# A change to a kernel

A Trainium2 kernel in raw Bass. Each change is traced through the code before it is run; then its result is given, and at the end why.

## The inputs

From the reference program:

~~~python
kernel_name = 'mk_macaron_d1_jaxref_r4_7f045b'
~~~

The reference program's inputs, by name, type and shape:

~~~text
L0_attn_hidden: float32 [8, 1024, 256]
L0_attn_Wk: float32 [64, 256]
L0_attn_Wv: float32 [64, 256]
L0_attn_Wq: float32 [64, 256]
L0_attn_Wo: float32 [256, 64]
L0_attn_ckw: float32 [64, 4]
L0_attn_ckb: float32 [64]
L0_attn_cvw: float32 [64, 4]
L0_attn_cvb: float32 [64]
L0_attn_cqw: float32 [64, 4]
L0_attn_cqb: float32 [64]
L0_attn_mW1: float32 [64, 64]
L0_attn_mW2: float32 [64, 64]
L0_attn_aW: float32 [64, 256]
L0_attn_ab: float32 [64]
L0_attn_eW: float32 [64, 256]
L0_attn_eb: float32 [64]
L0_attn_tW: float32 [64, 256]
L0_attn_tb: float32 [64]
L0_attn_norm_g: float32 [256]
L0_attn_gW: float32 [256, 256]
L0_attn_gb: float32 [256]
L0_ffn_gate_w: float32 [256, 8]
L0_ffn_w1: float32 [8, 256, 1024]
L0_ffn_w2: float32 [8, 1024, 256]
~~~

## The kernel

This version passes the check below. Parts that the changes do not touch are left out, as marked.

~~~python
from contextlib import ExitStack
import concourse.bass as bass
from concourse import mybir
F32 = mybir.dt.float32
F32R = mybir.dt.float32r
BF16 = mybir.dt.bfloat16
I32 = mybir.dt.int32
ALU = mybir.AluOpType
ACT = mybir.ActivationFunctionType
AX = mybir.AxisListType
P = 128
B, S, H = 8, 1024, 256
D = 64
CH = 128
# ... lines 15 to 20 left out
ST = SLOTS // P
PAIRS = E // 2
# ... lines 23 to 50 left out
class Router:
    def __init__(self, nc, sems, ctx, ps, t, name, tiles, blocks):
        def sb(n, shape, dt=F32):
            return ctx.enter_context(nc.sbuf_tensor(f"{name}_{n}", shape, dt))
# ... lines 55 to 84 left out
    def slots(self, dve, q, lg, last=False):
# ... lines 86 to 129 left out
    def hots(self, dve, q):
        v, t, n = self.nc.vector, self.t, self.tiles
        hot, rows, pairs, shape = self.col_hot, self.row_hot, n // 2, [P, n // 2, ST, 2]
# ... lines 133 to 147 left out
        for lo, hi in self.pieces:
            g, part = slice(lo, hi), [P, hi - lo, P, 2]
            v.tensor_tensor(rows[:, g, :, :], bc(row[:, g, :, :], part), bc(two.unsqueeze(1), part),
# ... lines 151 to 174 left out
        last = self.nc.tensor.matmul(tot, self.t["ones_bf"][:], hot, start=True, stop=True)
# ... lines 176 to 184 left out
    def tabulate(self, pe, q):
# ... lines 186 to 189 left out
        for m in range(n):
            for i, (lo, _) in enumerate(self.pieces):
# ... lines 192 to 197 left out
def route(nc, sems, ctx, ps, t, name, weights, rows_stored):
    router = Router(nc, sems, ctx, ps, t, name, NT, 1)
    with nc.Block() as block:
        @block.sync
        def _(sp):
# ... lines 203 to 206 left out
        def _(act):
# ... lines 208 to 211 left out
        def _(dve):
# ... lines 213 to 216 left out
        def _(pe):
# ... lines 218 to 221 left out
class Weights:
    UNITS = ("up", 0), ("up", 1), ("down", 0), ("down", 1)
    def __init__(self, nc, ctx, sems, t, name, rows_dram, passes_before):
        def sb(n, unit, dt):
            shape = [P, KH, F] if unit[0] == "up" else [P, KF, H]
            return ctx.enter_context(nc.sbuf_tensor(f"{name}_{n}_{unit[0]}{unit[1]}", shape, dt))
        self.nc, self.t, self.rows_dram, self.passes_before = nc, t, rows_dram, passes_before
        self.rows = t["rows"]
# ... lines 230 to 240 left out
    def gather(self, g):
        for i in range(PT):
            j = g * PT + i
            self.nc.gpsimd.indirect_dma_start(self.rows[:, j, :], None, self.rows_dram,
# ... lines 245 to 262 left out
def experts(nc, sems, ctx, ps, t, name, weights, result_dram, x_copy=None, copied=None, later=None, spent=None,
            gathers_made=False):
    def sem(n):
        return sems[n]
    def sb(n, shape, dt=F32):
        return ctx.enter_context(nc.sbuf_tensor(f"{name}_{n}", shape, dt))
    UP, DOWN = Weights.UNITS[0:2], Weights.UNITS[2:4]
    rows, gathered, before = weights.rows, weights.gathered, weights.passes_before * PAIRS
# ... lines 271 to 318 left out
    with nc.Block() as block:
        @block.sync
        def _(sp):
# ... lines 322 to 345 left out
        def _(pool):
# ... lines 347 to 351 left out
            def scatter(g):
                for n, i in enumerate(ORDER):
                    j = g * PT + i
                    pool.wait_ge(y_read, PT * g + n + 1)
                    nc.gpsimd.indirect_dma_start(result_dram,
                                                 bass.IndirectOffsetOnAxis(t["scatter_index"][:, j:j + 1], 0),
                                                 rows[:, j, :], None,
# ... lines 359 to 382 left out
        def _(dve):
            v = nc.vector
            def norm_tiles(g, tiles):
                for i in tiles:
                    dve.wait_ge(gathered[i], 16 * (before + g + 1))
                    v.bn_stats(stats[:, i, :], rows[:, bass.ds(g * PT + i, 1), :].rearrange("p o h -> p (o h)")
# ... lines 389 to 398 left out
            def normalise_tiles(g, tiles, nth):
                dve.wait_ge(rstd_done, nth + 1)
                for i in tiles:
                    v.tensor_scalar(normed[:, i, :], rows[:, bass.ds(g * PT + i, 1), :].rearrange("p o h -> p (o h)"),
# ... lines 403 to 445 left out
            def finish(g, n):
                tile = ORDER[n]
                dve.wait_ge(y_done, PT * g + n + 1)
                r = rows[:, bass.ds(g * PT + tile, 1), :].rearrange("p o h -> p (o h)")
# ... lines 450 to 522 left out
        def _(act):
# ... lines 524 to 601 left out
        def _(pe):
            mm = nc.tensor.matmul
            def passes(dst, high_l, low_l, high_r, low_r, start, stop):
                mm(dst, high_l, high_r, start=start, stop=False)
                mm(dst, high_l, low_r, start=False, stop=False)
                return mm(dst, low_l, high_r, start=False, stop=stop)
            def logits(g, first):
# ... lines 609 to 611 left out
                for k in range(KH):
                    for j in range(PT - 1):
                        mm(ps[j * GATE_COLS:(j + 1) * GATE_COLS, 5, 0:P], t["gate_c"][:, k, :],
                           normedT[:, k, j * P:(j + 1) * P], start=(k == 0), stop=(k == KH - 1))
                for k in range(KH):
                    last = mm(ps[:, 5, 2 * P:2 * P + E], normedT[:, k, (PT - 1) * P:PT * P], t["gate_c"][:, k, 0:E],
# ... lines 618 to 635 left out
            def first_up():
# ... lines 637 to 640 left out
                for k in range(KH):
                    mm(dst, high[:, k, m], normedT_high[:, k, n], start=(k == 0), stop=False)
                    mm(dst, low[:, k, m], normedT_high[:, k, n], start=False, stop=False)
                pe.wait_ge(turned_split, TURNS - 1)
                for k in range(KH):
                    last = mm(dst, high[:, k, m], normedT_low[:, k, n], start=False, stop=(k == KH - 1))
# ... lines 647 to 665 left out
            def middle(g):
# ... lines 667 to 670 left out
                for f in range(KF):
                    for i in range(2):
                        last = mm(ps[i * D:(i + 1) * D, 6, 0:H], shared[i][:, f, :], weights.raw[DOWN[i]][:, f, :],
# ... lines 674 to 704 left out
            for f in range(10):
                mm(ps[:, 7, :], weights.high[UP[0]][:, 0, 0:P], weights.high[UP[0]][:, 0, 0:512], start=True, stop=True)
# ... lines 707 to 712 left out
def first_route(nc, sems, moe, ctx, ps, t, xT_dram, weights, x_copy, x_copied):
    def sem(n):
        return sems[n]
# ... lines 716 to 731 left out
    with nc.Block() as block:
        @block.sync
        def _(sp):
# ... lines 735 to 745 left out
        def _(act):
# ... lines 747 to 755 left out
        def _(pool):
# ... lines 757 to 759 left out
        def _(dve):
# ... lines 761 to 782 left out
        def _(pe):
            mm = nc.tensor.matmul
            def products(i):
# ... lines 786 to 789 left out
                for k in range(KH):
                    for j in range(4):
                        last = mm(ps[j * WIDE:(j + 1) * WIDE, i % 2, 0:2 * P].rearrange("p (h c) -> p h c", h=2),
# ... lines 793 to 801 left out
            for k in range(KH):
                last = mm(ps[:, 3, 0:E], stage[:, 3, :], t["gate_w"][:, k, :], start=(k == 0), stop=(k == KH - 1))
# ... lines 804 to 817 left out
class AttentionInputs:
    def __init__(self, nc, ctx, sems, t, d):
# ... lines 820 to 833 left out
        self.state = start[:, 0:3 * D * B].rearrange("p (b n) -> p b n", b=B)
        self.norm_g = start[:, 3 * D * B:3 * D * B + H]
        self.x_norm, self.x_res = (t["rows"][:, i * B:(i + 1) * B, :] for i in range(2))
# ... lines 837 to 846 left out
        for n, own, other in (slice(0, B // 2), slice(0, D), slice(D, P)), (slice(B // 2, B), slice(D, P), slice(0, D)):
            self.loads += [
                (self.state[own, n, 0:D], d["w2T"][:, n, :]), (self.state[own, n, D:2 * D], d["w1T"][:, n, :]),
                (self.state[own, n, 2 * D:3 * D], d["w2T"][:, n, :]), (self.read_w[own, n, 0:D], d["w2T"][:, n, :]),
                (self.read_w[other, n, 0:D], d["minus_i"][:, n, :])]
# ... lines 852 to 868 left out
def memory_attention(nc, sems, moe, ctx, ps, t, x_dram, out_dram, given):
    def sem(n):
        return sems[n]
# ... lines 872 to 875 left out
    HALF = B // 2
# ... lines 877 to 882 left out
    UPPER, LOWER = slice(0, D), slice(D, P)
    SIDES = (slice(0, HALF), UPPER, LOWER), (slice(HALF, B), LOWER, UPPER)
    IN_TURN = [(h * HALF + b, SIDES[h][1]) for b in range(HALF) for h in range(2)]
# ... lines 886 to 890 left out
    raw_kv, raw_q = sb("raw_kv", [P, B, TAPS - 1 + CH]), sb("raw_q", [P, B, TAPS - 1 + CH])
    keep, eta = sb("keep", [P, B, CH]), sb("eta", [P, B, CH])
    mom = sb("mom", [P, B, CH])
    sig_ae = mom[:].rearrange("p b n -> p (b n)")
    carry = sb("carry", [P, B, CH])
    theta_log = sb("theta_log", [P, B, D])
    theta_sum = sb("theta_sum", [P, B])
    lead, idents = sb("lead", [P, B, CH]), sb("idents", [P, B, CH])
    Q, QAB = given.lent[0:2]
    KV = given.lent[2:4]
    P1, M, AB = sb("P1", [P, B, CH]), sb("M", [P, B, CH]), sb("AB", [P, B, CH])
    spare = sb("spare", [P, 1])
    KM, MIX = sb("KM", [P, B, 2, D]), sb("MIX", [P, B, P])
    GATES, ENDS = two("GATES", [P, B, H + D]), two("ENDS", [P, B, 2])
    THETA, KNORM = two("THETA", [P, B]), two("KNORM", [P, B])
    state, read_w = [given.state, sb("state1", [P, B, 3 * D])], given.read_w
    bend, hid, slope = sb("bend", [P, B, D]), sb("hid", [P, B, D]), sb("slope", [P, B, D])
    hid_m = sb("hid_m", [P, B, 2, D])
    squares = sb("squares", [P, 3, B, D])
    dpre, grad_w1, grad_w2 = sb("dpre", [P, B, D]), sb("grad_w1", [P, B, D]), sb("grad_w2", [P, B, D])
    k_sq, first_k_sq = dpre, grad_w1
    nsum = sb("nsum", [P, 3, B])
    n1, n2, n3, n4, n5, factor = (sb(f"n{i}", [P, B]) for i in range(6))
    hid2, hid2_ab = (sb(n, [P, B, CH]) for n in ("hid2", "hid2_ab"))
    P2 = hid2
    retrieved = sb("retrieved", [P, HALF, CH])
    o_sq = squares[:].rearrange("p a b n -> p (a b n)")[:, 0:HALF * H].rearrange("p (b n) -> p b n", n=H)
    o_sum, o_mean, o_rs = sb("o_sum", [P, B]), sb("o_mean", [P, B]), sb("o_rs", [P, B])
    x2T = given.x2T
    along = sb("along", [P, 2, P])
    unread = sb("unread", [P, 1])
    consts, folded, rounded = sem("consts"), sem("folded"), sem("rounded")
    x_loaded, x_loaded_late = sem("x_loaded"), sem("x_loaded_late")
    stats_done, moments_done, rstd_done, x_normed = sem("stats_done"), sem("moments_done"), sem("rstd_done"), sem("x_normed")
    var_done, n_clipped, powered = sem("var_done"), sem("n_clipped"), sem("powered")
    x_turned, x_turned_copied, x_turned_split = sem("x_turned"), sem("x_turned_copied"), sem("x_turned_split")
    kv_made, kv_copied, q_made, q_copied = sem("kv_made"), sem("kv_copied"), sem("q_made"), sem("q_copied")
    shift_ready = sem("shift_ready")
    kv_conv, q_conv, halo_kv, halo_q = sem("kv_conv"), sem("q_conv"), sem("halo_kv"), sem("halo_q")
    ae_made, ae_sig, rates_made, keep_ready, eta_ready = (sem(n) for n in ("ae_made", "ae_sig", "rates_made", "keep_ready", "eta_ready"))
    mom_ready, carry_ready, m_ready, ab_ready, ends_ready = (sem(n) for n in ("mom_ready", "carry_ready", "m_ready", "ab_ready", "ends_ready"))
    qab_ready, mix_ready = sem("qab_ready"), sem("mix_ready")
    gate_made, gate_read = sem("gate_made"), sem("gate_read")
    t_abs, t_exp, t_ln, t_soft, t_sum, theta_ready = (sem(n) for n in ("t_abs", "t_exp", "t_ln", "t_soft", "t_sum", "theta_ready"))
    k_turned, k_squared, km_ready, knorm_ready = (sem(n) for n in ("k_turned", "k_squared", "km_ready", "knorm_ready"))
    qk_made, p1_ready = sem("qk_made"), sem("p1_ready")
    pre_made, bend_ready, hid_ready, tmp_ready, slope_ready = (sem(n) for n in ("pre_made", "bend_ready", "hid_ready", "tmp_ready", "slope_ready"))
    hid_turned, hid_turned_copied, hid_m_ready = sem("hid_turned"), sem("hid_turned_copied"), sem("hid_m_ready")
    res_made, dpre_ready, squared, nsum_ready, small = (sem(n) for n in ("res_made", "dpre_ready", "squared", "nsum_ready", "small"))
    grad_w1_ready, grad_w2_ready = sem("grad_w1_ready"), sem("grad_w2_ready")
    pre2_made, hid2_ready, hid2_ab_ready = (sem(n) for n in ("pre2_made", "hid2_ready", "hid2_ab_ready"))
    hh_made, p2_ready, ret_made, ret_copied = (sem(n) for n in ("hh_made", "p2_ready", "ret_made", "ret_copied"))
    state_made, state_copied, state_turned, w2_copied, gram_made, gram_copied = (
        sem(n) for n in ("state_made", "state_copied", "state_turned", "w2_copied", "gram_made", "gram_copied"))
    o_made, o_squared, o_meaned, o_rs_ready, gated_ready = (sem(n) for n in ("o_made", "o_squared", "o_meaned", "o_rs_ready", "gated_ready"))
    res_loaded, x2_ready, x2_stored, x2_turned, x2_turned_copied = (
        sem(n) for n in ("res_loaded", "x2_ready", "x2_stored", "x2_turned", "x2_turned_copied"))
    lg_made, lg_along, lg_turned, lg_read = sem("lg_made"), sem("lg_along"), sem("lg_turned"), sem("lg_read")
# ... lines 949 to 954 stand in the diff
    out_v = out_dram.rearrange("(b c t) h -> c t b h", b=B, t=CH)
    def step_of(a, c):
        return a[bass.ds(c, 1), :, :, :].rearrange("o t b h -> t (o b) h")
    loads = given.loads
    A, BB, C, DD = (ps[:, 2 * i:2 * i + 2, :] for i in range(4))
    def wide(pair):
        return pair.rearrange("p a (b n) -> p (a b) n", n=CH)
    FIRST_GATES = BB, A, DD, BB
    paired = DD[:, 0, :].rearrange("p (s n) -> p s n", n=CH)
    def pair_of(s):
        return [(slice(q * D, (q + 1) * D), s // 2 * HALF + 2 * q + s % 2) for q in range(2)]
    with nc.Block() as block:
        @block.sync
        def _(sp):
            def load_res(c):
                sp.dma_start(x_res[:], step_of(x_v, c)).then_inc(res_loaded, 16)
            def store(c):
                sp.dma_start(step_of(out_v, c), x_res[:]).then_inc(x2_stored, 16)
            load_res(0)
            for n, s in moe.items():
                if not n.startswith("pool_dma"):
                    sp.sem_clear(s)
            for c in range(NCH - 1):
                sp.wait_ge(x2_ready, 2 * c + 2)
                store(c)
                sp.wait_ge(x2_stored, 16 * c + 16)
                sp.wait_ge(x2_turned, 2 * c + 2)
                load_res(c + 1)
            sp.wait_ge(x2_ready, 2 * NCH - 1)
            sp.wait_ge(x2_late, 1)
            store(NCH - 1)
        @block.gpsimd
        def _(pool):
            g = nc.gpsimd
            def query_decay(c, very_first):
                pool.wait_ge(ab_ready, c + 1)
                pool.wait_ge(q_conv, TAPS * c + TAPS)
                if not very_first:
                    pool.wait_ge(pre2_made, c)
                g.tensor_tensor(QAB[:], Q[:], AB[:], ALU.mult).then_inc(qab_ready, 1)
            def mix(c, very_first):
                pool.wait_ge(ab_ready, c + 1)
                if not very_first:
                    pool.wait_ge(state_made, c)
                for n, own, other in SIDES:
                    g.tensor_tensor(MIX[:, n, own], bc(fold[:].unsqueeze(1), [P, HALF, D]),
                                    bc(AB[:, n, CH - 1:CH], [P, HALF, D]), ALU.mult)
                    g.tensor_tensor(MIX[:, n, other], bc((fold_low if own is UPPER else fold_high)[:].unsqueeze(1), [P, HALF, D]),
                                    bc(carry[:, n, CH - 1:CH], [P, HALF, D]), ALU.mult).then_inc(mix_ready, 1)
            def hidden(c, par, first):
                pool.wait_ge(ends_ready, c + 1)
                pool.wait_ge(hid_ready, c + 1)
                if not first:
                    pool.wait_ge(state_made, c)
                g.tensor_tensor(hid_m[:], bc(hid[:].unsqueeze(2), [P, B, 2, D]),
                                bc(ENDS[par][:].unsqueeze(3), [P, B, 2, D]), ALU.mult).then_inc(hid_m_ready, 1)
            def setup():
                for n, own, other in SIDES:
                    g.memset(carry[own, n, :], 0.0)
                    g.memset(state[0][other, n, :], 0.0).then_inc(folded, 1)
# ... lines 1015 to 1072 left out
        def _(dve):
# ... lines 1074 to 1112 left out
            def tap(c, lane, n):
# ... lines 1114 to 1120 left out
                for (m, _, _), w_m in zip(SIDES, w):
# ... lines 1122 to 1152 left out
            def carry_scans(c, first):
                if not first:
                    dve.wait_ge(mix_ready, 2 * c)
                for n, _, other in SIDES:
                    last = v.tensor_tensor_scan(run(carry[other, n, :]), run(eta[other, n, :]), run(lead[other, n, :]),
# ... lines 1158 to 1174 left out
            def ends(c, par, first):
# ... lines 1176 to 1178 left out
                for i, (n, _, _) in enumerate(SIDES):
# ... lines 1180 to 1186 left out
                    dve.wait_ge(gate_made, 4 * c + i + 1)
                    src = FIRST_GATES[i] if first_chunk else A if i % 2 else BB
                    v.tensor_tensor(GATES[par][:, 2 * i:2 * i + 2, :], src[:, :, 0:H + D],
                                    bc(b_gt[:].unsqueeze(1), [P, 2, H + D]), ALU.add).then_inc(gate_read, 1)
            def softplus(c, par):
                dve.wait_ge(t_ln, c + 1)
                v.scalar_tensor_tensor(theta_log[:], GATES[par][:, :, H:], 0.0, theta_log[:], ALU.max,
                                       ALU.add).then_inc(t_soft, 1)
            def thetas(c, par):
                dve.wait_ge(t_soft, c + 1)
                v.tensor_reduce(theta_sum[:], theta_log[:], AX.X, ALU.add).then_inc(t_sum, 1)
                dve.wait_ge(t_sum, c + 1)
                v.tensor_scalar(THETA[par][:], theta_sum[:], -0.1 * 0.2 / D, None, ALU.mult).then_inc(theta_ready, 1)
            def keys(c, par, first):
                dve.wait_ge(k_turned, c + 1)
                dve.wait_ge(ends_ready, c + 1)
                if not first:
                    dve.wait_ge(state_made, c)
                for n, own, _ in SIDES:
                    last = v.tensor_tensor(KM[:, n, :, :], bc(wide(BB)[:, n, own].unsqueeze(2), [P, HALF, 2, D]),
                                           bc(ENDS[par][:, n, :].unsqueeze(3), [P, HALF, 2, D]), ALU.mult)
                last.then_inc(km_ready, 1)
            def key_norms(c, par, sq=k_sq):
                dve.wait_ge(k_squared, c + 1)
                v.tensor_reduce(KNORM[par][:], sq[:], AX.X, ALU.add).then_inc(knorm_ready, 1)
            def scores(c):
                dve.wait_ge(qk_made, c + 1)
                v.tensor_tensor(P1[:], wide(A), M[:], ALU.mult).then_inc(p1_ready, 1)
            def slope_of(c):
                dve.wait_ge(hid_ready, c + 1)
                dve.wait_ge(bend_ready, c + 1)
                v.scalar_tensor_tensor(slope[:], hid[:], 1.0, bend[:], ALU.subtract, ALU.mult).then_inc(tmp_ready, 1)
                dve.wait_ge(tmp_ready, c + 1)
                v.scalar_tensor_tensor(slope[:], hid[:], 1.0, slope[:], ALU.add, ALU.subtract).then_inc(slope_ready, 1)
            def residual(c):
                dve.wait_ge(res_made, c + 1)
                dve.wait_ge(slope_ready, c + 1)
                v.scalar_tensor_tensor(dpre[:], wide(C)[:, :, D:P], 0.5, slope[:], ALU.mult, ALU.mult).then_inc(dpre_ready, 1)
            def gradient_norms(c, par):
                dve.wait_ge(squared, 3 * c + 3)
                v.tensor_reduce(nsum[:], squares[:], AX.X, ALU.add).then_inc(nsum_ready, 1)
                dve.wait_ge(nsum_ready, c + 1)
                dve.wait_ge(knorm_ready, c + 1)
                v.tensor_tensor(n1[:], nsum[:, 0, :], nsum[:, 1, :], ALU.mult).then_inc(small, 1)
                v.tensor_tensor(n2[:], nsum[:, 2, :], KNORM[par][:], ALU.mult).then_inc(small, 1)
                dve.wait_ge(small, 4 * c + 2)
                v.tensor_tensor(n3[:], n1[:], n2[:], ALU.add).then_inc(small, 1)
                dve.wait_ge(small, 4 * c + 3)
                v.tensor_scalar(n4[:], n3[:], 0.04, EPS * EPS, ALU.mult, ALU.max).then_inc(n_clipped, 1)
            def gradients(c, par):
                dve.wait_ge(powered, c + 1)
                dve.wait_ge(theta_ready, c + 1)
                v.scalar_tensor_tensor(factor[:], n5[:], 1.0, THETA[par][:], ALU.min, ALU.mult).then_inc(small, 1)
                dve.wait_ge(small, 4 * c + 4)
                v.tensor_tensor(grad_w1[:], dpre[:], bc(factor[:].unsqueeze(2), [P, B, D]),
                                ALU.mult).then_inc(grad_w1_ready, 1)
                v.tensor_tensor(grad_w2[:], wide(C)[:, :, 0:D], bc(factor[:].unsqueeze(2), [P, B, D]),
# ... lines 1244 to 1249 stand in the diff
                dve.wait_ge(hid2_ab_ready, c + 1)
                v.tensor_tensor(P2[:], wide(DD), M[:], ALU.mult).then_inc(p2_ready, 1)
            def output_mean(c, h):
                n = slice(h * HALF, (h + 1) * HALF)
                dve.wait_ge(o_squared, B * c + HALF * (h + 1))
                v.tensor_scalar(o_mean[:, n], o_sum[:, n], 1.0 / H, EPS, ALU.mult, ALU.add).then_inc(o_meaned, 1)
            def gated_output(c, par, h, src=DD, mean_of_second=False):
                dve.wait_ge(o_rs_ready, 2 * c + h + 1)
                src = src.rearrange("p a (b n) -> p (a b) n", n=H)
                for b in range(HALF):
                    if b == 1 and mean_of_second:
                        output_mean(c, 1)
                    bb = h * HALF + b
                    last = v.scalar_tensor_tensor(GATES[par][:, bb, 0:H], src[:, b, :], o_rs[:, bb:bb + 1],
                                                  GATES[par][:, bb, 0:H], ALU.mult, ALU.mult)
                last.then_inc(gated_ready, 1)
            def logits(c):
                dve.wait_ge(lg_turned, c + 1)
                v.tensor_copy(t["logits"][:].rearrange("p (b c) e -> p b c e", c=NCH)[:, :, bass.ds(c, 1), :],
                              C[:, 1, 2 * P:4 * P].rearrange("p (b o w) -> p b o w", o=1, w=GATE_COLS)[:, :, :, 0:E]
                              ).then_inc(lg_read, 1)
            def earlier_marks(c):
                dve.wait_ge(lg_read, c + 1)
                lg = t["logits"][:].rearrange("p (b c) e -> p b c e", c=NCH)[:, :, 0:c, :]
                marks(nc, dve, t, lg, lg, *(t[n][:].rearrange("p (b c) -> p b c", c=NCH)[:, :, 0:c] for n in ("top", "rank")),
                      t["onehot"][:].rearrange("p (b c) e -> p b c e", c=NCH)[:, :, 0:c, :], mark_chain, 0, marked)
            def last_decayed_hidden(c, h):
                n = slice(h * HALF, (h + 1) * HALF)
                dve.wait_ge(hid2_ready, c + h + 1)
                v.tensor_tensor(hid2_ab[:, n, :], hid2[:, n, :], AB[:, n, :], ALU.mult).then_inc(hid2_ab_ready, 1)
            def last_second_scores(c, h):
                n = slice(h * HALF, (h + 1) * HALF)
                dve.wait_ge(hh_made, c + h + 1)
                dve.wait_ge(hid2_ab_ready, c + h + 1)
                v.tensor_tensor(P2[:, n, :], wide(DD)[:, n, :], M[:, n, :], ALU.mult).then_inc(p2_ready, 1)
            def last_step(c, par):
                slope_of(c)
                output_mean(c - 1, 1)
                residual(c)
                gated_output(c - 1, 1 - par, 1)
                gradient_norms(c, par)
                softplus(c, par)
                thetas(c, par)
                gradients(c, par)
                for h in range(2):
                    last_decayed_hidden(c, h)
                for h in range(2):
                    last_second_scores(c, h)
                output_mean(c, 0)
                gated_output(c, par, 0, mean_of_second=True)
                dve.wait_ge(res_loaded, 16 * c + 16)
                dve.wait_ge(gated_ready, 2 * c + 1)
                v.tensor_tensor(x_res[:, 0:HALF, :], x_res[:, 0:HALF, :], GATES[par][:, 0:HALF, 0:H],
                                ALU.add).then_inc(x2_ready, 1)
                gated_output(c, par, 1, A)
                dve.wait_ge(gated_ready, 2 * c + 2)
                v.tensor_tensor(x_res[:, HALF:B, :], x_res[:, HALF:B, :], GATES[par][:, HALF:B, 0:H],
# ... lines 1307 to 1378 left out
        def _(act):
# ... lines 1380 to 1401 left out
            def kv_projection(c):
                act.wait_ge(halo_kv, c + 1)
                act.wait_ge(kv_made, c + 1)
                s.copy(raw_kv[:, :, TAPS - 1:], wide(A)).then_inc(kv_copied, 1)
            def last_tap(c, par, first):
# ... lines 1407 to 1409 left out
                for (n, _, _), w in zip(SIDES, conv_kv):
# ... lines 1411 to 1413 left out
            def q_projection(c, very_first):
                act.wait_ge(halo_q, c + 1)
                act.wait_ge(q_made, c + 1)
                s.copy(raw_q[:, :, TAPS - 1:], wide(C if very_first else BB)).then_inc(q_copied, 1)
# ... lines 1418 to 1430 left out
                             bias=half_b_ae[:, 0:1], scale=0.5).then_inc(ae_sig, 1)
            def keep_rates(c, first):
                src = DD if first else BB
                act.wait_ge(rates_made, 2 * c + 1)
                if not first:
                    act.wait_ge(ab_ready, c)
                for n, own, _ in SIDES:
                    s.activation(carry[own, n, 0:1], wide(src)[own, n, 0:1], ACT.Copy, bias=0.95, scale=-0.05)
                s.activation(keep[:, :, 1:], wide(src)[:, :, 1:], ACT.Copy, bias=0.95, scale=-0.05).then_inc(keep_ready, 1)
            def momentum_rates(c):
                act.wait_ge(rates_made, 2 * c + 2)
                for n, _, other in SIDES:
                    s.activation(lead[other, n, 0:1], wide(A)[other, n, 0:1], ACT.Copy, bias=0.5, scale=0.45)
                s.activation(eta[:, :, 1:], wide(A)[:, :, 1:], ACT.Copy, bias=0.5, scale=0.45).then_inc(eta_ready, 1)
            def magnitudes(c, par, first):
                act.wait_ge(gate_read, 4 * c + 4)
                if not first:
                    act.wait_ge(t_sum, c)
                s.activation(theta_log[:], GATES[par][:, :, H:], ACT.Abs).then_inc(t_abs, 1)
            def exponentials(c):
                act.wait_ge(t_abs, c + 1)
                s.activation(theta_log[:], theta_log[:], ACT.Exp, scale=-1.0).then_inc(t_exp, 1)
            def logarithms(c):
                act.wait_ge(t_exp, c + 1)
                s.activation(theta_log[:], theta_log[:], ACT.Ln, bias=1.0).then_inc(t_ln, 1)
            def softplus_table():
                s.preload_act_table_set("natural_log_exp_and_others")
            def silu_table():
                s.preload_act_table_set("silu_and_others")
            def keys(c, first, final=False):
                if final:
                    act.wait_ge(k_turned, c + 1)
                else:
                    act.wait_ge(km_ready, c + 1)
                if not first:
                    act.wait_ge(grad_w1_ready, c)
                for n, own, _ in SIDES:
                    last = s.activation((first_k_sq if first else k_sq)[:, n, :], wide(BB)[:, n, own], ACT.Square)
                last.then_inc(k_squared, 1)
            def hidden(c, first):
                act.wait_ge(pre_made, c + 1)
                if not first:
                    act.wait_ge(slope_ready, c)
                    act.wait_ge(hid_m_ready, c)
                s.activation(hid[:], wide(C)[:, :, 0:D], ACT.Silu).then_inc(hid_ready, 1)
                s.activation(bend[:], wide(C)[:, :, 0:D], ACT.Tanh, scale=0.5).then_inc(bend_ready, 1)
            def hidden_turned(c, par, first):
                act.wait_ge(hid_turned, c + 1)
                for n, own, _ in SIDES:
                    last = s.copy(KV[par][own, n, :], wide(C)[own, 1:HALF + 1, :] if own is UPPER else wide(C)[own, n, :])
                last.then_inc(hid_turned_copied, 1)
                if not first:
                    output_norms(c - 1, first, 1)
                    act.wait_ge(o_squared, B * c)
                s.activation(squares[:, 0, :, :], hid[:], ACT.Square).then_inc(squared, 1)
            def gradients(c):
                act.wait_ge(dpre_ready, c + 1)
                s.activation(squares[:, 1, :, :], wide(C)[:, :, 0:D], ACT.Square).then_inc(squared, 1)
# ... lines 1489 to 1495 stand in the diff
            def new_state(c, par):
                act.wait_ge(state_made, c + 1)
                new = wide(C)
                s.copy(state[1 - par][:, HALF:B, 0:D], new[:, HALF:B, D:P])
                s.copy(state[1 - par][:, :, D:3 * D], new).then_inc(state_copied, 1)
                for n, own, _ in SIDES:
                    last = s.copy(read_w[own, n, 0:D], new[own, n, D:P])
                last.then_inc(state_copied, 1)
            def new_turned(n):
                act.wait_ge(state_turned, n + 1)
                for n, own, other in SIDES:
                    last = s.mul(read_w[other, n, D:P], wide(C)[other, n, own], -1.0)
                last.then_inc(w2_copied, 1)
            def new_gram(n):
                act.wait_ge(gram_made, n + 1)
                for n, own, _ in SIDES:
                    last = s.copy(read_w[own, n, D:P], C[:, 0, :].rearrange("p (b n) -> p b n", n=D)[own, n, :])
                last.then_inc(gram_copied, 1)
            def output_norms(c, first, h, src=DD):
                act.wait_ge(o_made, 2 * c + h + 1)
                if h or not first:
                    act.wait_ge(o_squared, B * c + HALF * h)
                if h == 0 and not first:
                    act.wait_ge(o_meaned, 2 * c)
                o = src.rearrange("p a (b n) -> p (a b) n", n=H)
                for b in range(HALF):
                    bb = h * HALF + b
                    s.activation(o_sq[:, b, :], o[:, b, :], ACT.Square,
                                 accum_out=o_sum[:, bb:bb + 1]).then_inc(o_squared, 1)
            def result_turned(c, h, src=DD):
                act.wait_ge(x2_turned, 2 * c + h + 1)
                s.copy(x2T[:, :, h * HW:(h + 1) * HW], src).then_inc(x2_turned_copied, 1)
            def last_second_hidden(c, h):
                n = slice(h * HALF, (h + 1) * HALF)
                act.wait_ge(pre2_made, c + h + 1)
                s.activation(hid2[:, n, :], wide(DD)[:, n, :], ACT.Silu).then_inc(hid2_ready, 1)
            def last_retrieve(c, h):
                act.wait_ge(ret_made, c + h + 1)
                s.copy(retrieved[:, 2 * h:2 * h + 2, :], BB[:, h, 0:2 * CH].rearrange("p (s n) -> p s n", n=CH)
                       ).then_inc(ret_copied, 1)
            def last_step(c, par):
                hidden_turned(c, par, False)
                gradients(c)
                result_turned(c - 1, 0)
                result_turned(c - 1, 1)
                last_second_hidden(c, 0)
                last_second_hidden(c, 1)
                last_retrieve(c, 0)
                last_retrieve(c, 1)
                output_norms(c, False, 0)
                output_norms(c, False, 1, A)
                logits(c - 1)
            def step(c, par, first, load=True, final=False):
                turned(c + 1, False, load)
                if not first:
                    hidden_turned(c, par, first)
                gradients(c)
# ... lines 1553 to 1589 left out
            s.activation(unread[:], t["minus_half"][:, 0:1], ACT.Silu)
# ... lines 1591 to 1614 left out
            result_turned(NCH - 1, 1, DD)
            logits(NCH - 1)
        @block.tensor
        def _(pe):
            mm = nc.tensor.matmul
# ... lines 1620 to 1631 left out
            def passes(dst, high_l, low_l, high_r, low_r, start, stop):
                mm(dst, high_l, high_r, start=start, stop=False)
                mm(dst, high_l, low_r, start=False, stop=False)
                return mm(dst, low_l, high_r, start=False, stop=stop)
# ... lines 1636 to 1654 left out
            def rate_rows(dst, rows):
                for h in range(2):
                    last = mm(dst[:, h, :], mean[rows, :], sig_ae[rows, h * HW:(h + 1) * HW], start=True, stop=True)
                last.then_inc(rates_made, 1)
            def first_rates():
                pe.wait_ge(ae_sig, 1)
                pe.wait_ge(kv_copied, 1)
                rate_rows(DD, slice(0, D))
# ... lines 1663 to 1670 left out
            def gate_pair(c, i, dst):
                for j in range(2):
                    b = 2 * i + j
                    n = slice(b * CH, (b + 1) * CH)
                    for k in range(KH):
                        last = passes(dst[:, j, 0:H + D], xT_high[:, k, n], xT_low[:, k, n],
                                      w_high[:, k, GT_COLS], w_low[:, k, GT_COLS], k == 0, k == KH - 1)
                last.then_inc(gate_made, 1)
            def gates(c, i):
                if i == 0:
                    pe.wait_ge(keep_ready, c + 1)
                elif i == 1:
                    pe.wait_ge(eta_ready, c + 1)
                else:
                    pe.wait_ge(gate_read, 4 * c + i - 1)
                gate_pair(c, i, A if i % 2 else BB)
            def turn_keys(par, dst):
                for b in range(B):
                    last = nc.tensor.transpose(wide(dst)[:, b, :], KV[par][:, b, :], t["ident"][:])
                last.then_inc(k_turned, 1)
            def score(par, dst):
                for b, rows in IN_TURN:
                    last = mm(wide(dst)[:, b, :], KV[par][rows, b, :], Q[rows, b, :], start=True, stop=True)
                last.then_inc(qk_made, 1)
            def keys(c, par, first=False):
                pe.wait_ge(kv_conv, TAPS * c + TAPS)
                pe.wait_ge(gate_read, 4 * c + (4 if first else 3))
                turn_keys(par, BB)
            def queries(c, par):
                pe.wait_ge(q_conv, TAPS * c + TAPS)
                pe.wait_ge(gate_read, 4 * c + 4)
                score(par, A)
            def hidden(c, par, first):
                pe.wait_ge(kv_conv, TAPS * c + TAPS)
                pe.wait_ge(gram_copied, c + 1)
                if not first:
                    pe.wait_ge(state_copied, 2 * c)
                    pe.wait_ge(lg_read, c)
                for b, rows in IN_TURN:
                    last = mm(wide(C)[:, b, 0:D], KV[par][rows, b, :], state[par][rows, b, D:2 * D], start=True, stop=True)
                last.then_inc(pre_made, 1)
            def hidden_turned(c):
                pe.wait_ge(consts, 16 * len(loads))
                pe.wait_ge(hid_ready, c + 1)
                pe.wait_ge(bend_ready, c + 1)
                for b in range(1, B):
                    last = nc.tensor.transpose(wide(C)[:, b, :], hid[:, b - 1:b + 1, :].rearrange("p b n -> p (b n)"),
                                               t["ident"][:])
                last.then_inc(hid_turned, 1)
            def residual(c, par):
                pe.wait_ge(hid_turned_copied, c + 1)
                pe.wait_ge(gram_copied, c + 1)
                for b in range(B):
                    last = mm(wide(C)[:, b, :], KV[par][:, b, :], read_w[:, b, :], start=True, stop=True)
                last.then_inc(res_made, 1)
            def second_hidden(c, par, first):
                pe.wait_ge(grad_w1_ready, c + 1)
                pe.wait_ge(p1_ready, c + 1)
# ... lines 1729 to 1739 stand in the diff
                    pe.wait_ge(grad_w1_ready, c + 1)
                    pe.wait_ge(p1_ready, c + 1)
                    pe.wait_ge(qab_ready, c + 1)
                    pe.wait_ge(x2_turned_copied, 2 * c)
                for b in range(h * HALF, (h + 1) * HALF):
                    for rows in (slice(0, D), slice(D, P)):
                        mm(wide(DD)[rows, b, :], state[par][:, b, D:2 * D], QAB[:, b, :], start=True, stop=False)
                    for rows in (slice(0, D), slice(D, P)):
                        last = mm(wide(DD)[rows, b, :], grad_w1[:, b, :], P1[:, b, :], start=False, stop=True)
                last.then_inc(pre2_made, 1)
            def last_second_scores(c, par, h):
                pe.wait_ge(hid2_ready, c + h + 1)
                n, rows, _ = SIDES[h]
                for b in range(n.start, n.stop):
                    last = mm(wide(DD)[:, b, :], KV[par][rows, b, :], hid2[rows, b, :], start=True, stop=True)
                last.then_inc(hh_made, 1)
            def last_retrieve(c, par, h):
                pe.wait_ge(hid2_ab_ready, c + h + 1)
                pe.wait_ge(p2_ready, c + h + 1)
                pe.wait_ge(grad_w2_ready, c + 1)
                pe.wait_ge(k_squared, c + 1)
                for s in range(2 * h, 2 * h + 2):
                    at = BB[:, h, (s % 2) * CH:(s % 2 + 1) * CH]
                    for rows, b in pair_of(s):
                        mm(at[rows, :], state[par][:, b, 2 * D:3 * D], hid2_ab[:, b, :], start=True, stop=False)
                    for rows, b in pair_of(s):
                        last = mm(at[rows, :], grad_w2[:, b, :], P2[:, b, :], start=False, stop=True)
# ... lines 1767 to 1772 stand in the diff
            def retrieve(c, par):
                pe.wait_ge(hid2_ab_ready, c + 1)
                pe.wait_ge(p2_ready, c + 1)
                for s in range(HALF):
                    for rows, b in pair_of(s):
                        mm(paired[rows, s, :], state[par][:, b, 2 * D:3 * D], hid2_ab[:, b, :], start=True, stop=False)
                    for rows, b in pair_of(s):
                        last = mm(paired[rows, s, :], grad_w2[:, b, :], P2[:, b, :], start=False, stop=True)
                last.then_inc(ret_made, 1)
            def new_state(c, par):
                pe.wait_ge(mix_ready, 2 * c + 2)
                pe.wait_ge(km_ready, c + 1)
                pe.wait_ge(hid_m_ready, c + 1)
                pe.wait_ge(grad_w2_ready, c + 1)
                for b in range(B):
                    dst = wide(C)[:, b, :]
                    mm(dst, MIX[:, b, :], state[par][:, b, D:3 * D], start=True, stop=False, skip_group_check=True)
                    mm(dst[:, 0:D], KM[:, b, :, :].rearrange("p a n -> p (a n)"), grad_w1[:, b, :],
                       start=False, stop=False, skip_group_check=True)
                    last = mm(dst[:, D:P], hid_m[:, b, :, :].rearrange("p a n -> p (a n)"), grad_w2[:, b, :],
                              start=False, stop=True, skip_group_check=True)
                last.then_inc(state_made, 1)
            def turn_state(st):
                for b in range(B):
                    cols = slice(D, 3 * D) if b < HALF else slice(0, 2 * D)
                    last = nc.tensor.transpose(wide(C)[:, b, :], st[:, b, cols], t["ident"][:])
                last.then_inc(state_turned, 1)
            def gram(n):
                pe.wait_ge(consts, 16 * len(loads))
                pe.wait_ge(w2_copied, n + 1)
                for n, own, other in SIDES:
                    for b in range(n.start, n.stop):
                        w2 = read_w[other, b, D:P]
                        last = mm(C[own, 0, b * D:(b + 1) * D], w2, w2, start=True, stop=True)
                last.then_inc(gram_made, 1)
            def outputs(c, h, dst=DD):
                if h == 0:
                    pe.wait_ge(ret_copied, c + 1)
                elif dst is DD:
                    pe.wait_ge(gated_ready, 2 * c + 1)
                else:
                    pe.wait_ge(ret_copied, c + 2)
                for s in range(2 * h, 2 * h + 2):
                    for rows, b in pair_of(s):
                        last = mm(dst[:, b % HALF // 2, (b % 2) * H:(b % 2 + 1) * H], retrieved[rows, s, :], w_o[rows, :],
                                  start=True, stop=True)
                last.then_inc(o_made, 1)
            def turn_result(c, h):
                pe.wait_ge(x2_ready, 2 * c + h + 1)
                if h == 0:
                    pe.wait_ge(gated_ready, 2 * c + 2)
                else:
                    pe.wait_ge(x2_turned_copied, 2 * c + 1)
                turn_half(h, DD)
            def last_turn_result(c):
                unread_products(8, 0)
                pe.wait_ge(x2_ready, 2 * c + 1)
# ... lines 1830 to 1832 left out
                turn_half(1, DD)
# ... lines 1834 to 1841 left out
            def logit_products(c, halves=(0, 1)):
                for h in halves:
                    pe.wait_ge(x2_turned_copied, 2 * c + h + 1)
                    for k in range(KH):
                        for j in range(HALF):
                            cols = slice(j * GATE_COLS, (j + 1) * GATE_COLS)
                            n = slice((h * HALF + j) * CH, (h * HALF + j + 1) * CH)
                            last = mm(C[cols, 1, h * CH:(h + 1) * CH], t["gate_c"][:, k, :], x2T[:, k, n],
# ... lines 1850 to 1857 left out
            def unread_products(n, bank=1, dst=C):
                for i in range(n):
                    mm(dst[:, bank, :], w_high[:, 0, 0:P], w_high[:, 0, 0:512], start=True, stop=True)
# ... lines 1861 to 1881 left out
            def step(c, par, first):
# ... lines 1883 to 1905 left out
                turn_state(state[1 - par])
# ... lines 1907 to 1922 left out
            turn_state(state[0])
            unread_products(5, 1, DD)
# ... lines 1925 to 1955 left out
def build(nc, d):
    with ExitStack() as sems, ExitStack() as first_sems, ExitStack() as whole:
        def keep(n, shape, dt=F32):
            return whole.enter_context(nc.sbuf_tensor(n, shape, dt))
        ps = whole.enter_context(nc.psum_tensor("ps", [P, 8, 512], F32))
        t = {
# ... lines 1962 to 1969 left out
            "w1": d["w1"], "w2": d["w2"], "rows": keep("weights_rows", [P, ST, H]),
# ... lines 1971 to 2038 left out
~~~

## The check

Each version is built for the chip and then run in the instruction-level simulator with its race detector on. The run must end, and the outputs must be finite and agree with the reference within bounds. A version can fail by a data race, a semaphore race, a deadlock, NaN or inf, wrong values, a read of memory that it has not written, or a refusal by the build. The simulator fills memory that was never written with NaN and refuses most reads of bytes that still belong to an earlier tile. The race detector takes semaphore waits and drains, with what follows from them, as order. Queue order serves between TensorE's matmuls and transposes, except in the row-tile case below; on another engine it does not order a compute instruction's write after an earlier compute instruction's read, whatever the distance. It also counts as data races, when nothing orders them, two engines on one PSUM bank and 32-partition quadrant, reads included; two matmuls from different row tiles of one tiling mode into one bank and quadrant; and two Pool instructions in which different Q7 cores both read or both write the same 16 partitions, the cores being counted from each operand's start partition. A wait on an engine's compute instruction covers its earlier compute instructions. Most reads of SBUF or PSUM bytes last written under another tensor's name are refused, padding included.

## Change 1, to the kernel above

~~~diff
--- before.py
+++ after.py
@@ -949,6 +949,7 @@
     x2_late = sem("x2_late")
     mark_chain, marked = sem("mark_chain"), sem("marked")
     b_halved = sem("b_halved")
+    hid2_doubled = sem("hid2_doubled")
     half_b_ae = sb("half_b_ae", [P, 1])
     x_normed_late = sem("x_normed_late")
     x_v = x_dram.rearrange("(b c t) h -> c t b h", b=B, t=CH)
@@ -1244,6 +1245,7 @@
                                 ALU.mult).then_inc(grad_w2_ready, 1)
             def decayed_hidden(c):
                 dve.wait_ge(hid2_ready, c + 1)
+                dve.wait_ge(hid2_doubled, c + 1)
                 v.tensor_tensor(hid2_ab[:], hid2[:], AB[:], ALU.mult).then_inc(hid2_ab_ready, 1)
             def second_scores(c, par):
                 dve.wait_ge(hh_made, c + 1)
@@ -1489,7 +1491,12 @@
                 s.activation(squares[:, 2, :, :], dpre[:], ACT.Square).then_inc(squared, 1)
             def second_hidden(c):
                 act.wait_ge(pre2_made, c + 1)
-                s.activation(hid2[:], wide(DD), ACT.Silu).then_inc(hid2_ready, 1)
+                for n, own, _ in SIDES:
+                    last = s.activation(hid2[own, n, :], wide(DD)[own, 0:HALF, :], ACT.Silu)
+                last.then_inc(hid2_ready, 1)
+                for n, own, other in SIDES:
+                    last = s.activation(hid2[other, n, :], wide(DD)[own, 0:HALF, :], ACT.Silu)
+                last.then_inc(hid2_doubled, 1)
             def retrieve(c):
                 act.wait_ge(ret_made, c + 1)
                 s.copy(retrieved[:], paired).then_inc(ret_copied, 1)
@@ -1729,11 +1736,13 @@
                 pe.wait_ge(qab_ready, c + 1)
                 if not first:
                     pe.wait_ge(x2_turned_copied, 2 * c)
-                for b in range(B):
-                    for rows in (slice(0, D), slice(D, P)):
-                        mm(wide(DD)[rows, b, :], state[par][:, b, D:2 * D], QAB[:, b, :], start=True, stop=False)
-                    for rows in (slice(0, D), slice(D, P)):
-                        last = mm(wide(DD)[rows, b, :], grad_w1[:, b, :], P1[:, b, :], start=False, stop=True)
+                for i in range(HALF):
+                    for n, own, _ in SIDES:
+                        b = n.start + i
+                        mm(wide(DD)[own, i, :], state[par][:, b, D:2 * D], QAB[:, b, :], start=True, stop=False)
+                    for n, own, _ in SIDES:
+                        b = n.start + i
+                        last = mm(wide(DD)[own, i, :], grad_w1[:, b, :], P1[:, b, :], start=False, stop=True)
                 last.then_inc(pre2_made, 1)
             def last_second_hidden(c, par, h):
                 if h == 0:
@@ -1767,6 +1776,7 @@
                 last.then_inc(ret_made, 1)
             def second_scores(c, par):
                 pe.wait_ge(hid2_ready, c + 1)
+                pe.wait_ge(hid2_doubled, c + 1)
                 for b, rows in IN_TURN:
                     last = mm(wide(DD)[:, b, :], KV[par][rows, b, :], hid2[rows, b, :], start=True, stop=True)
                 last.then_inc(hh_made, 1)
~~~

### Trace

1. The diff, hunk by hunk.
- Hunk 1: a new semaphore name, `hid2_doubled`, taken through `sem(...)`.
- Hunk 2: DVE `decayed_hidden` gains a wait `hid2_doubled >= c + 1` before it reads `hid2`.
- Hunk 3: ACT `second_hidden` replaces one Silu of [128, 8, 128] with four of [64, 4, 128]. Two go from `wide(DD)[own, 0:HALF]` to `hid2[own, n]`, then inc `hid2_ready`. Two go from the same source to `hid2[other, n]`, then inc `hid2_doubled`.
- Hunk 4: PE `second_hidden` writes each batch once, in its own half, at column block `i` of `wide(DD)`. Per chunk this is 16 matmuls instead of 32, all in PSUM bank 6.
- Hunk 5: PE `second_scores` gains a wait on `hid2_doubled`.

2. PSUM geometry. `DD = ps[:, 6:8, :]` and `wide` makes (a b), so blocks 0..3 lie in bank 6 and 4..7 in bank 7. `SIDES` is (0:4, UPPER 0..63, LOWER) and (4:8, LOWER 64..127, UPPER). For i=0, b=0 goes to partitions 0..63, block 0, and b=4 to partitions 64..127, block 0. For i=2 the batches are 2 and 6 at block 2. For i=3 they are 3 and 7 at block 3, bytes 1536..2047 of the bank. Eight batches fill eight distinct half-blocks with no overlap.

3. Does a start flag wipe a partial sum? Per i the order is start upper, start lower, accumulate upper, accumulate lower. The Trainium skill's PSUM page gives the cleared region as the bank times the quadrants written. The upper start clears quadrants 0 and 1, and the lower one clears 2 and 3. The upper group of i=0 is closed before i=1 issues its start on those quadrants. The clear touches bits and not data, so finished block 0 survives. Each accumulate finds its own bit set by the start just before. The sums are correct.

4. Row tiles in bank 6. `state[par][:, b, D:2 * D]`, `QAB[:, b, :]`, `grad_w1[:, b, :]` and `P1[:, b, :]` all span 128 partitions, so every matmul uses the full row height. Only column tiles 0 and 64 differ, and these lie in disjoint quadrants. The shapes are K=128, M=64, N=128, with output [64, 128]. The row-tile conflict does not arise here.

5. Do the values match the old ones? Before, both `rows` halves of batch b received products of the same operands, so upper and lower halves of `DD[:, b]` were equal. Now ACT writes `hid2[0:64, 0:4]` from `DD[0:64, 0:4]` (batches 0..3) and `hid2[64:128, 4:8]` from `DD[64:128, 0:4]` (batches 4..7). The second pair writes `hid2[64:128, 0:4]` from `DD[0:64]` and `hid2[0:64, 4:8]` from `DD[64:128]`. All four quarters are filled, each from its own batches. No NaN quarter is left, and nothing reads an unwritten part of DD: bank 7 is not read by these Silus.

6. Is an ACT instruction from partitions 0..63 to 64..127 legal? Input and output start partitions are separate, each at 0 or 64, with 64 partitions apiece. The SBUF page of the Trainium skill gives an operand its own start address and the instruction one channel count, which is 64 on both sides here. The PSUM source is fp32 and the destination fp32 SBUF, with shape [64, 4, 128] on both. The Trainium skill names no rule that ties output start to input start for ScalarE. A small doubt remains about the builder, but the operand form is ordinary.

7. DVE readers. `decayed_hidden` reads all of `hid2`. `hid2_ready` reaches c+1 after the own halves. `hid2_doubled` reaches c+1 after the fourth Silu and, by the check's rule, covers the three before it. For c=0 it waits for 1. For the last ordinary chunk, NCH-2, it waits for NCH-1, which is that chunk's increment. The read is ordered.

8. PE readers and writers. `second_scores` reads `hid2[rows, b]` and overwrites both DD banks. Could it write bank 6 while ACT still reads it for the doubling? `pe.wait_ge(hid2_doubled, c + 1)` stands before the first matmul, so ACT's reads are finished. `hh_made` then follows, and DVE's read of DD waits on it. The bank conflict is closed.

9. `P2 = hid2` is an alias. DVE writes `P2` after `hh_made` (PE has read `hid2`) and `hid2_ab_ready` (DVE has read it). Both of those stand behind `hid2_doubled`, so ACT's late writes cannot land over `P2`. In the next chunk ACT writes `hid2` after `pre2_made` c+2. PE's retrieve of chunk c precedes that in PE order and is covered, and it in turn waited on `p2_ready`. All four Silus stand behind the same wait.

10. Who wrote DD before PE's `second_hidden`? The waits on `grad_w1_ready`, `p1_ready`, `qab_ready` and `x2_turned_copied` all stand, and the new footprint is a subset of the old one. The order of PE steps in lines 1883 to 1905 is left out. With fewer bytes written, no new overlap comes from this side. ACT's extra read time in bank 6 is bounded by the new wait as long as the next DD writer is `second_scores`, as the dependency chain demands.

11. The final chunk. `last_second_hidden` on PE and ACT still uses both halves and all blocks, and increments `hid2_ready` to NCH and NCH+1. Its readers wait for c+h+1 with c=NCH-1, and none wait on `hid2_doubled`. No missing increment appears, and the counts agree.

12. Deadlock and semaphore race. ACT issues the doubling without any wait after `pre2_made`, so PE and DVE cannot block it. `hid2_doubled` has one incrementing engine, with one increment per chunk. The creation of names inside `sems[n]` is in left-out lines, and the total number of semaphores cannot be formed.

13. Weighing. The riskiest new access is PE's overwrite of DD bank 6 against ACT's second pair of reads, closed by `pe.wait_ge(hid2_doubled, c + 1)`. Next is the alias write to `P2`, closed through `hh_made` and `hid2_ab_ready`. What is left is the partition-shifting Silu and the registration of the semaphore, neither of which shows a fault in the printed lines. The forecast is a pass.

Verdict before the run: it passes the check (chance of passing: 86 in 100).

### Result

The version passed the check. It also gave the right result on a Trainium2 chip.

## Why change 1 passed

A near version failed with a data race:

~~~text
PsumBankConflict: PSUM bank conflict (core 0): PE WRITE(ps) and the earlier Activation READ(ps) both use PSUM bank 6, partitions 0-31, and nothing orders them: the earlier instruction is Activation instruction #363 and engine PE is only synchronized with Activation instructions through #362.
Prior Instruction I-4264 : ACT Activation out=[dt.float32@att_hid2_set+65536:[[1024, 64], [1, 512]]] in=[dt.float32@ps_set+3072:[[4096, 64], [1, 512]], 0, 1, 0] func=ActivationFunctionType.Silu 
[cut]
~~~

From that version to this one:

~~~diff
--- before.py
+++ after.py
@@ -1777,4 +1777,5 @@
             def second_scores(c, par):
                 pe.wait_ge(hid2_ready, c + 1)
+                pe.wait_ge(hid2_doubled, c + 1)
                 for b, rows in IN_TURN:
                     last = mm(wide(DD)[:, b, :], KV[par][rows, b, :], hid2[rows, b, :], start=True, stop=True)
~~~

The place most easily broken is PSUM bank 6. The change makes ACT read `wide(DD)[own, 0:HALF, :]` twice. The first pair of Silus ends in `hid2_ready`, the second pair in `hid2_doubled`. `second_scores` then overwrites `wide(DD)[:, b, :]` on all 128 partitions, starting at bank 6. The rule comes from the check: a wait on an engine's compute instruction covers it and that engine's earlier compute instructions, not later ones. `pe.wait_ge(hid2_doubled, c + 1)` therefore has to stand before the first matmul.

The near version lacks exactly that line. Its message names Activation #363, a Silu that reads `ps_set+3072` over 64 partitions and 512 columns, which is bank 6, blocks 0 to 3. It writes `hid2` at +65536, which is 64 partitions of 1024 elements, so `hid2[64:128, 0:4]`: the first doubling Silu. PE is ordered only through #362, the last own-half Silu, which carries `hid2_ready`. PE's reads of `hid2[rows, b, :]` do not need this wait: `IN_TURN` takes each batch's `rows` from `SIDES[h][1]`, its own side, so every row it reads was written by the own-half pair that `hid2_ready` covers. The doubled halves are read by DVE in `decayed_hidden`, which has its own wait on `hid2_doubled` in both versions.

The trace in hindsight. The forecast was right. Step 8 decided it: it asked about PE overwriting bank 6 during ACT's doubling reads, and closed that with the line whose removal gives the near version's message. Steps 9 and 10 lean on the PE step order, which is left out, for the claims about the preceding retrieve and the next DD writer. Step 12 left the registration of `hid2_doubled` open; the build and the pass settle it. Step 6's doubt about a Silu from one partition half to the other is settled by the pass and by the right result on the chip. Steps 1 to 5 hold when recounted: eight half-blocks, 16 matmuls for 32, column tiles only.

To carry over. When one PSUM read is split into several with separate semaphores, check that the next engine to overwrite that bank waits for the last of the reads, and that its waits also cover every part of the copied data it consumes.
